# A change to a kernel

A Trainium2 kernel in raw Bass. Each change is traced through the code before it is run; then its result is given, and at the end why.

## The inputs

The reference program's inputs, by name, type and shape:

~~~text
x: float32 [3327, 128]
adj: float32 [3327, 3327]
L0_gnn_W: float32 [128, 128]
L0_gnn_b: float32 [128]
L1_gnn_cmt_weight: float32 [4096, 1]
L1_gnn_W: float32 [128, 128]
L1_gnn_a1: float32 [128, 1]
L1_gnn_a2: float32 [128, 1]
L2_gnn_node_weight: float32 [256, 128]
L2_gnn_node_bias: float32 [128]
L2_gnn_edge_weight: float32 [128, 128]
L2_gnn_edge_bias: float32 [128]
L3_gnn_gat_W: float32 [3, 128, 128]
L3_gnn_gat_a: float32 [3, 256, 1]
L3_gnn_edge_Wih: float32 [384, 128]
L3_gnn_edge_Whh: float32 [384, 128]
L3_gnn_edge_bih: float32 [384]
L3_gnn_edge_bhh: float32 [384]
L3_gnn_node_Wih: float32 [384, 128]
L3_gnn_node_Whh: float32 [384, 128]
L3_gnn_node_bih: float32 [384]
L3_gnn_node_bhh: float32 [384]
~~~

## The kernel

This version passes the check below. Parts that the changes do not touch are left out, as marked.

~~~python
from contextlib import ExitStack
import concourse.bass as bass
from concourse import mybir
from concourse.alu_op_type import AluOpType as ALU
ACT = mybir.ActivationFunctionType
AX = mybir.AxisListType
F32, BF16, F16, F8, I8, I32 = (mybir.dt.float32, mybir.dt.bfloat16, mybir.dt.float16, mybir.dt.float8e4,
                               mybir.dt.int8, mybir.dt.int32)
N, F = 3327, 128
P = 128
TILES = -(-N // P)
NP = TILES * P
GROUPS = TILES // 2
GW = 2 * P
CHUNKS = GROUPS
CW = 2 * GW
TURNED = 6
PLAIN = TILES - TURNED
# ... lines 19 to 25 stand in the diff
FAR = -1e30
MAX_WIDTH = 512
# ... lines 28 to 34 stand in the diff
WINDOWS = 14
HW_ = HEADS * WINDOWS
ROUND64 = 1.5 * 2.0 ** 23
SPAN = 40.0
def program(nc, d, out):
    ctx = ExitStack()
    with ctx:
        def sb(name, shape, dt=F32):
            return ctx.enter_context(nc.sbuf_tensor(name, shape, dt))
        def sem(name):
            return ctx.enter_context(nc.semaphore(name))
        x = sb("x", [P, TILES, F])
        y = sb("y", [P, TILES, F])
        xT = sb("xT", [P, NP])
        es = sb("es", [P, TILES, F])
        es_flat = es[:].rearrange("p t f -> p (t f)")
        shared = sb("shared", [P, NP])
        ring = sb("ring", [P, CHUNKS, CW])
        ring_flat = ring[:].rearrange("p c w -> p (c w)")
        arena = sb("arena", [P, TILES * NP // 4])
        def piece(space, at, width):
            return space[:, at:at + width]
        pos8 = arena[:].bitcast(F8).rearrange("p (t n) -> p t n", t=TILES)
        E = [piece(arena, k * NP, NP) for k in range(3)]
        rows = [piece(arena, 3 * NP, NP), piece(ring_flat, 0, NP), piece(ring_flat, NP, NP)]
        half_ = lambda space, k: space[:, k * NP // 2:(k + 1) * NP // 2].bitcast(BF16)
# ... lines 61 to 67 stand in the diff
        mbc_general = [piece(arena, k * NP, NP) for k in (3, 4)]
        turned_general = piece(arena, 5 * NP, NP)
# ... lines 70 to 72 left out
        WH_END = TILES * P // 2
        oh = piece(shared, WH_END, TILES * HW_ // 2).bitcast(BF16).rearrange("p (q c) -> p q c", c=WINDOWS)
# ... lines 75 to 90 stand in the diff
        gscr, g6 = (piece(bench, k * 6 * TILES, 6 * TILES).rearrange("p (t r) -> p t r", r=6) for k in range(2))
        hb = sb("hb", [P, 2, F])
        ident = sb("ident", [P, P])
        nid = sb("nid", [P, P])
        ones = sb("ones", [P, P])
        selE4 = sb("selE4", [P, 4, 2 * HEADS])
        selE = sb("selE", [P, 2 * HEADS])
        lone = sb("lone", [P, 1])
        others = sb("others", [P, 1])
        W1x = sb("W1x", [P, F + 1])
        W0 = sb("W0", [P, F])
        W1 = sb("W1", [P, F])
        ub_flat = ub[:].rearrange("p a n -> p (a n)")
        W1T = piece(ub_flat, 0, F)
        gWT = piece(ub_flat, F, HEADS * F).rearrange("p (k f) -> p k f", k=HEADS)
# ... lines 106 to 113 stand in the diff
        epsc = sb("epsc", [P, 1])
        padded = hb[:, 1, 0:64]
# ... lines 116 to 118 left out
        gru = sb("gru", [P, 4, G3])
        gb = sb("gb", [P, 2, 4, F])
# ... lines 121 to 125 left out
        rs, sd, D, dg, mn, fin, less_gap, rz = (cols[:, k, :] for k in range(8))
# ... lines 127 to 132 left out
        fm = few[:, 10:12]
        fr = sb("fr", [2, 4])
        row = sb("row", [1, 4])
        flag = sb("flag", [1, 4], I32)
# ... lines 137 to 150 left out
        ps = ctx.enter_context(nc.psum_tensor("ps", [P, 8, MAX_WIDTH], F32))
# ... lines 152 to 156 left out
        def Z0(par):
            return ps[:, (7, 0)[par], 0:GW].rearrange("p (a f) -> p a f", a=2)
        def GT(par):
            return ps[:, 4 + 2 * par:6 + 2 * par, :]
        V_kept = nc.dram_tensor("V_kept", [P, NP], F32, kind="Internal").ap()
# ... lines 162 to 191 stand in the diff
        root = sem("root")
        sd_done = sem("sd_done")
        D_done = sem("D_done")
        xs_done = sem("xs_done")
# ... lines 196 to 207 left out
        scored = sem("scored")
        scores_out = sem("scores_out")
# ... lines 210 to 217 stand in the diff
        exp1_part = sem("exp1_part")
        q1_part = sem("q1_part")
# ... lines 220 to 309 left out
        late_spaces = [one_space, LateCell(shared[:, NP // 2:NP // 2 + 8 * F], one_space),
                       LateCell(es_flat[:, 16 * F:24 * F], one_space)]
        LATE_AT = [3, 9, 15]
# ... lines 313 to 346 stand in the diff
        RP_ACT, FIRST = 5, 4
# ... lines 348 to 370 left out
        def either(eng, section, which, ready=None):
# ... lines 372 to 380 left out
        def ge(eng, s, value):
            if not isinstance(value, int) or value > 0:
                eng.wait_ge(s, value)
# ... lines 384 to 399 left out
        def _(sp):
            early = [(dst, d[name]) for dst, name in ((W0[:], "W0"), (W1[:], "W1"), (W1T, "W1T"), (a1, "a12"))]
# ... lines 402 to 404 left out
            for e in range(2):
                late += [(gb[:, e, 1:4].rearrange("p a f -> p (a f)"), d["gbi"][e:e + 1].to_broadcast([P, G3])),
# ... lines 407 to 445 stand in the diff
                sp.dma_start(dst, src).then_inc(late_in, 16)
            def layer2(general):
                if general:
                    for t in range(TILES):
# ... lines 450 to 454 left out
                        sp.dma_start(EL[0], d["adj"][t // 2, :, t % 2]).then_inc(gl_in, 16)
# ... lines 456 to 528 left out
        def _(pool):
# ... lines 530 to 594 left out
            def heads(general):
                if general:
                    return
                for n in range(HEADS * TILES):
                    t = n % TILES
                    pool.wait_ge(row_in[n % 3], (n // 3 + 1) * 16)
                    cut = row_at(n)[:, t * P:(t + 1) * P]
                    g_.tensor_tensor(cut, cut, nid[:], ALU.mult).then_inc(row_cut, 1)
            either(pool, heads, 2)
            for g in range(GROUPS):
                w = three_spaces[g % 3]
                pool.wait_ge(n_done, GROUPS + g + 1)
                g_.tensor_tensor(w.hm, x[:, 2 * g:2 * g + 2], w.n, ALU.subtract).then_inc(hm_done, 1)
        @block.scalar
        def _(act):
            A_ = nc.scalar.activation
            def copy_u(g):
                act.wait_ge(last_block, g // 2 + 1)
                ge(act, z_done, 2 + g - 1)
                A_(ub[:, g % 2, 0:GW], ps_flat[:, g * GW:(g + 1) * GW], ACT.Copy).then_inc(u_out, 1)
# ... lines 615 to 619 left out
            def roots(n, lo, hi):
                act.wait_ge(mv_done, n + 1)
                A_(std[:, lo:hi], var[:, lo:hi], ACT.Sqrt, bias=epsc[:], scale=1 / F).then_inc(root, 1)
            def turn_copy(n, b, bank, sums=None):
                o_, w = BLOCKS[b]
                act.wait_ge(turned, n + 1)
                if sums is None:
                    A_(xT[:, o_:o_ + w], ps[:, bank, 0:w], ACT.Copy).then_inc(xT_done, 1)
                    return
                real = min(w, N - o_)
                op = A_(xT[:, o_:o_ + real], ps[:, bank, 0:real], ACT.Copy, accum_out=sums[:, b:b + 1])
# ... lines 631 to 658 stand in the diff
                    dot(g - 3)
# ... lines 660 to 663 left out
            def row_scores(b):
                o_, w = BLOCKS[b]
                act.wait_ge(f1_done, b + 1)
                A_(rp[:, o_:o_ + w], ps[:, b, 0:w], ACT.Relu, bias=spans[:, 0:1]).then_inc(rp_done, 1)
            for b in range(NB):
                turn_copy(b, b, TURN1[b], xs7)
                if b == 2:
                    act.wait_ge(small, GAP_READY)
# ... lines 672 to 677 left out
            def layer2(general):
                if general:
                    for b, (o_, w) in enumerate(BLOCKS):
                        act.wait_ge(gl_mm, b + 1)
                        A_(shared[:, o_:o_ + w], ps[:, b, 0:w], ACT.Copy).then_inc(gl_bc, 1)
# ... lines 683 to 844 left out
            def node():
# ... lines 846 to 852 left out
                for g in range(GROUPS):
                    act.wait_ge(u7_done, g + 1)
                    ge(act, g3_done, GROUPS + g - 1)
                    A_(ub[:, g % 2, 0:GW], NU(g % 2), ACT.Copy, scale=1.0 / HEADS).then_inc(u7_out, 1)
# ... lines 857 to 864 left out
                act.wait_ge(small, OUT_READY)
                for t in range(OUT_VE, TILES):
                    A_(x[:, t], y[:, t], ACT.Identity, scale=rstd[:, t:t + 1], bias=diff[:, t:t + 1]).then_inc(x_rest, 1)
# ... lines 868 to 872 left out
        def _(pe):
            mm = nc.tensor.matmul
            pe.sem_inc(z_done, 2)
            pe.wait_ge(consts, CONSTS)
# ... lines 877 to 886 stand in the diff
                for tt in range(2):
                    last = mm(Z(par)[:, tt], lhsT=ub[:, par, tt * P:(tt + 1) * P], rhs=w, start=True, stop=True)
                last.then_inc(z_done, 1)
            def turn(first, before, banks):
                for b, (o_, w) in enumerate(BLOCKS):
                    pe.wait_ge(x_done, first + (o_ + w) // P)
                    if b >= len(banks):
                        pe.wait_ge(xT_done, before + b + 1 - len(banks))
# ... lines 895 to 949 stand in the diff
            keep_busy(3, xT[:, 0:MAX_WIDTH], 5)
            def spread_f1(b):
                o_, w = BLOCKS[b]
                pe.wait_ge(xT_done, b + 1)
                mm(ps[:, b, 0:w], lhsT=w12[:, 0:1].to_broadcast([P, P]), rhs=xT[:, o_:o_ + w], start=True, stop=True).then_inc(f1_done, 1)
            for b, (o_, w) in enumerate(BLOCKS):
# ... lines 956 to 958 left out
                for q in range(w // P):
                    last = nc.tensor.transpose(ps[:, TURN1[b], q * P:(q + 1) * P], x[:, o_ // P + q], ident[:])
# ... lines 961 to 970 stand in the diff
            def layer2(general):
                if general:
                    pe.wait_ge(gl_pre, 1)
                    mm(ps[:, 7, 0:P], lhsT=ones[:], rhs=hb[:, 0], start=True, stop=True).then_inc(gl_row, 1)
# ... lines 975 to 1028 left out
            def heads_vectors():
                pe.wait_ge(late_in, W_LATE)
# ... lines 1031 to 1037 stand in the diff
                        pe.wait_ge(u2_out, b + 1)
                        if negative:
                            pe.wait_ge(un_out, b + 1)
                        if b == 0:
                            pe.wait_ge(z_out, 2 + 2 * GROUPS)
                            pe.wait_ge(small, V6_READY)
                        ge(pe, z2_out, b - 1)
                        parts = [(ub, 0), (upb, 1)] + ([(unb, 2)] if negative else [])
                        for tt, t in enumerate(tiles_of(b)):
                            for k, (u, w) in enumerate(parts):
                                last = mm(ps[:, 6 + b % 2, tt * P:(tt + 1) * P], lhsT=u[:, b % 2, tt * P:(tt + 1) * P],
                                          rhs=W2[:, w], start=(k == 0), stop=(k == len(parts) - 1))
                        last.then_inc(z2_done, 1)
                    for n, b, t, o_, w in chunks():
# ... lines 1052 to 1063 left out
                        first, final = t == 0, t == TILES - 1
# ... lines 1065 to 1255 left out
                def node():
                    def node_gates(g):
# ... lines 1258 to 1264 left out
                        for tt in range(2):
# ... lines 1266 to 1269 left out
                            last = mm(gt[:, F:4 * F], lhsT=ut, rhs=gru[:, 2], start=False, stop=True)
                        last.then_inc(g3_done, 1)
                    for g in range(GROUPS):
# ... lines 1273 to 1275 left out
                        for tt in range(2):
                            last = nc.tensor.transpose(NU(g % 2)[:, tt * P:(tt + 1) * P], es[:, g * 2 + tt], ident[:])
# ... lines 1278 to 1297 left out
        def _(ve):
            v = nc.vector
            steps = [0]
            def step(ins):
                ins.then_inc(small, 1)
                steps[0] += 1
                ve.wait_ge(small, steps[0])
            ve.sem_inc(z_out, 2)
            step(v.memset(epsc[:], EPS))
# ... lines 1307 to 1313 stand in the diff
                step(v.tensor_tensor(W1x[:, 0:F], W1[:], ps[:, 7, P:2 * P], ALU.subtract))
# ... lines 1315 to 1321 stand in the diff
                step(v.tensor_tensor(gru[:, 3], gru[:, 3], ps[:, 6, P:P + G3], ALU.subtract))
                check(steps[0], V6_READY)
# ... lines 1324 to 1328 left out
                step(v.tensor_scalar(state_weights[:, G3:], state_weights[:, G3:], lone[:], None, ALU.mult))
                step(v.tensor_scalar(others[:], lone[:], -1.0, 1.0, ALU.mult, ALU.add))
# ... lines 1331 to 1337 stand in the diff
                step(v.tensor_scalar(w2_sum, w2_sum, -1.0, None, ALU.mult))
            def tile(a, t):
                return a[:, bass.ds(t, 1)].rearrange("p o f -> p (o f)")
            def column(a, t):
# ... lines 1342 to 1412 stand in the diff
                    op = v.bn_stats(stats[:, 2 * g + tt], y[:, 2 * g + tt])
# ... lines 1414 to 1434 left out
            def split_x(c):
                cut = slice(2 * c, 2 * c + 2)
                ve.wait_ge(x_done, TILES + 2 * c + 2)
                v.tensor_copy(x16[:, cut, 0], x[:, cut]).then_inc(x16_done, 1)
                ve.wait_ge(x16_done, 2 * c + 1)
                v.tensor_tensor(x16[:, cut, 1], x[:, cut], x16[:, cut, 0], ALU.subtract).then_inc(x16_done, 1)
            def column_scores(t):
# ... lines 1442 to 1448 left out
                    step(v.tensor_scalar(nf2, f2, -1.0, None, ALU.mult))
                if t == 5:
# ... lines 1451 to 1463 stand in the diff
                    v.tensor_scalar(flag[0:1, 1:2], row[0:1, 2:3], SPAN, None, ALU.is_le)
                    v.scalar_tensor_tensor(flag[0:1, BOTH:BOTH + 1], row[0:1, 2:3], SPAN, flag[0:1, 0:1], ALU.is_le,
                                           ALU.min).then_inc(flag_ready, 1)
# ... lines 1467 to 1955 left out
                node()
            either(ve, heads_and_node, 2)
def check(got, want):
    assert got == want, (got, want)
DIAG_READY = 3
W2_READY = 7
MIN_READY = 11
FM_READY = 19
FR_READY = 21
# ... lines 1965 to 1980 left out
def kernel(**inputs):
# ... lines 1982 to 1987 left out
    adj = np.pad(get("adj"), ((0, pad), (0, pad)))
    adjT = adj.T
# ... lines 1990 to 1992 left out
    arrays = {
# ... lines 1994 to 1999 stand in the diff
        "W1": get("L1_gnn_W"),
# ... lines 2001 to 2019 left out
~~~

## The check

Each version is built for the chip and then run in the instruction-level simulator with its race detector on. The run must end, and the outputs must be finite and agree with the reference within bounds. A version can fail by a data race, a semaphore race, a deadlock, NaN or inf, wrong values, a read of memory that it has not written, or a refusal by the build. The simulator fills memory that was never written with NaN and refuses most reads of bytes that still belong to an earlier tile.

## Change 1, to the kernel above

~~~diff
--- before.py
+++ after.py
@@ -19,7 +19,9 @@
 SC = TURNED * P
 MC = NP - SC
 PITCH = NP // 4
-NAT_STEPS = 24
+STRIP_TILES = TURNED
+TAIL = 3
+LAST_STEPS = TILES - TAIL
 HEADS = 3
 ALPHA = 0.2
 EPS = 1e-5
@@ -28,7 +30,6 @@
 BLOCKS = [(o, min(MAX_WIDTH, NP - o)) for o in range(0, NP, MAX_WIDTH)]
 NB = len(BLOCKS)
 BT = MAX_WIDTH // P
-HALF = 3 * MAX_WIDTH
 G3 = 3 * F
 VR = 6 * HEADS
 WIN = 128.0
@@ -61,7 +62,9 @@
         tops = [half_(shared, 0), half_(arena, 8), half_(arena, 9)]
         below = [half_(arena, 10 + k) for k in range(3)]
         UT = shared
-        nat = [shared[:], es_flat, xT[:], y[:].rearrange("p t f -> p (t f)")]
+        nat = [shared[:], xT[:]]
+        y_flat = y[:].rearrange("p t f -> p (t f)")
+        S = piece(y_flat, 0, MC)
         turned_tile = [piece(ring_flat, 0, NP), piece(ring_flat, NP, NP)]
         EL = [es_flat, turned_tile[1], turned_tile[0], shared[:]]
         rp = xT
@@ -75,16 +78,16 @@
         WS = WH_END + TILES * HW_ // 2
         T3, tw, dl, a0 = (piece(shared, WS + k * BT * HW_, BT * HW_) for k in range(4))
         ub = sb("ub", [P, 2, MAX_WIDTH])
-        thrown = sb("thrown", [P, NP])
+        spare = sb("spare", [P, MC + MC // 2])
+        trash = piece(spare, MC, MC // 2).bitcast(BF16)
         upb = piece(es_flat, 0, 2 * MAX_WIDTH).rearrange("p (a n) -> p a n", a=2)
         unb = piece(es_flat, 16 * F, 2 * MAX_WIDTH).rearrange("p (a n) -> p a n", a=2)
         binned = unb
         bench = sb("bench", [P, 4 * GW])
         stage = piece(bench, 2 * GW, 2 * GW).rearrange("p (a n) -> p a n", a=2)
-        w2_diag = piece(bench, 2 * GW, P)
-        scaled = piece(bench, 0, 4 * P).rearrange("p (a n) -> p a n", a=4)
+        scaled = piece(bench, 0, 8 * P).rearrange("p (a n) -> p a n", a=8)
         hb4 = piece(bench, 0, BT * F).rearrange("p (a f) -> p a f", a=BT)
-        summed0 = piece(bench, 2 * GW, BT * F).rearrange("p (a f) -> p a f", a=BT)
+        summed0 = piece(bench, GW, BT * F).rearrange("p (a f) -> p a f", a=BT)
         nm16 = piece(bench, 2 * GW, 2 * GW).bitcast(F16).rearrange("p (a n) -> p a n", a=2)[:, :, 0:MAX_WIDTH]
         Q78 = TILES * HEADS
         raw, e_, dd, idx, ctr, tt_, r1, r2, v_ = (piece(bench, k * Q78, Q78) for k in range(9))
@@ -106,8 +109,10 @@
         a1 = piece(ub_flat, 4 * F, 2)
         ga = piece(ub_flat, 4 * F + 2, 2 * HEADS).rearrange("p (k a) -> p k a", a=2)
         b2_two = piece(ub_flat, 5 * F, 2 * F).rearrange("p (k f) -> p k f", k=2)
+        quarters = piece(ub_flat, 5 * F, 2 * F).rearrange("p (k f) -> p k f", k=2)
+        w2_diag = piece(ub_flat, 7 * F, F)
         w2_row = hb[:, 1]
-        yw = piece(ring_flat, 0, NP).rearrange("p (t f) -> p t f", t=TILES)
+        yw = shared[:].rearrange("p (t f) -> p t f", t=TILES)
         w12 = sb("w12", [P, 2])
         W2 = sb("W2", [P, 3, F])
         gW = sb("gW", [P, HEADS, F])
@@ -162,30 +167,27 @@
         points_kept = nc.dram_tensor("points_kept", [HEADS, NP], BF16, kind="Internal").ap()
         weights_in = sem("weights_in")
         x_in = sem("x_in")
-        w2_spread = sem("w2_spread")
+        side_product = sem("side_product")
         yw_done = sem("yw_done")
         dot_done = sem("dot_done")
         gl_pre = sem("gl_pre")
         gl_row = sem("gl_row")
         late_in = sem("late_in")
         consts = sem("consts")
-        wprod = sem("wprod")
-        late_prod = sem("late_prod")
-        nat_in = [sem(f"nat_in{k}") for k in range(4)]
-        nat_used = sem("nat_used")
+        strips_in = [sem(f"strips_in{n}") for n in range(STRIP_TILES)]
+        nat_in = [sem("nat_in0"), sem("nat_in1")]
         pos_done = sem("pos_done")
-        tile_in = [sem("tile_in0"), sem("tile_in1")]
+        added = sem("added")
+        tile_in = [sem(f"tile_in{k}") for k in range(4)]
         tile_used = sem("tile_used")
-        rows_turned = sem("rows_turned")
-        last_half = sem("last_half")
-        strip_act = sem("strip_act")
-        strip_ve = sem("strip_ve")
+        kept_used = sem("kept_used")
+        quarter_out = sem("quarter_out")
+        row_total = sem("row_total")
         last_block = sem("last_block")
         summed = sem("summed")
         checked = sem("checked")
         diag_done = sem("diag_done")
         small = sem("small")
-        flag_row = sem("flag_row")
         flag_ready = sem("flag_ready")
         ring_in = [sem(f"ring_in{c}") for c in range(CHUNKS)]
         ring_free = sem("ring_free")
@@ -210,8 +212,6 @@
         picked = sem("picked")
         picked_out = sem("picked_out")
         f1_done = sem("f1_done")
-        span_turned = sem("span_turned")
-        span_spread = sem("span_spread")
         rp_done = sem("rp_done")
         rp_rest = sem("rp_rest")
         low1_part = sem("low1_part")
@@ -313,34 +313,36 @@
         three_spaces = [Cells(ring_flat[:, 16 * F * n:16 * F * (n + 1)]) for n in range(3)]
         state_weights = gb[:, 1].rearrange("p a f -> p (a f)")
         WEIGHTS_A_TILE, WEIGHTS_PE, WEIGHTS_VE = 4, 8, 9
+        W1_PRODUCTS, W2_SPREAD, FLAG_ROW, SPAN_TURNED, SPAN_SPREAD, LATE_PRODUCTS = range(1, 7)
         OUT_VE, OUT_MID = 14, 20
         CONSTS = 6 + 2 * WINDOWS
         W_EARLY, W_LATE = 16 * 5, 16 * 13
         gru_flat = gru[:].rearrange("p a f -> p (a f)")
         arena_rows = arena[:].rearrange("p (t w) -> p t w", t=TILES)
+        gb_flat = gb[:].rearrange("p e a f -> p (e a f)")
+        aside_strips = {0: piece(gru_flat, 0, SC), 22: piece(gru_flat, SC, SC), 1: piece(gb_flat, 0, SC), 2: piece(y_flat, MC, SC)}
         def strip(t):
-            return piece(gru_flat, 0, SC) if t == 0 else piece(arena, (t - 1) * PITCH, SC)
-        CUTS = [list(range(t, min(t + 4, TILES))) for t in range(1, TILES, 4)]
-        CUTS[-1].append(0)
-        CUT_ACT, CUT_VE = (0,), (1, 2, 3, 4, 5, 6)
+            if t in aside_strips:
+                return aside_strips[t]
+            return piece(spare, (t - 23) * SC, SC) if t > 22 else piece(arena, (t - 1) * PITCH, SC)
         below_zero = less_gap
-        def cut_bank(n, q):
-            return (n * len(CUTS) + q) % 8
-        def cut_copied(eng, c):
-            n, q = divmod(c, len(CUTS))
-            if q in CUT_ACT:
-                eng.wait_ge(strip_act, n * len(CUT_ACT) + CUT_ACT.index(q) + 1)
-            else:
-                eng.wait_ge(strip_ve, n * len(CUT_VE) + CUT_VE.index(q) + 1)
-        def strip_parts(n, q):
-            at = (TURNED - 1 - n) * P
-            full = [t for t in CUTS[q] if t]
-            source = ps[:, cut_bank(n, q), :].rearrange("p (a f) -> p a f", f=P)
-            yield arena_rows[:, full[0] - 1:full[-1], at:at + P], source[:, 0:len(full)]
-            if len(full) < len(CUTS[q]):
-                yield strip(0)[:, at:at + P], source[:, len(full)]
-        def scanned_until(s):
-            return min(TILES, TURNED + max(0, (s + 1) * PLAIN // NAT_STEPS))
+        tile_space = [piece(ring_flat, 0, MC), piece(ring_flat, NP, MC), piece(es_flat, 0, MC), piece(spare, 0, MC)]
+        SLOT = [(0, 1, 2)[s % 3] if s < 8 else (3, 2, 0, 1)[s % 4] for s in range(TILES)]
+        SLOT_BEFORE = [max((j for j in range(s) if SLOT[j] == SLOT[s]), default=None) for s in range(TILES)]
+        def tile_count(s):
+            return 16 * SLOT[:s + 1].count(SLOT[s])
+        def nat_width(t):
+            return min(t + 3, TILES) * P
+        def added_width(t):
+            return min(t - 2, PLAIN) * P
+        def total_count(n):
+            return 2 * n + 2 if n < STRIP_TILES else STRIP_TILES + n + 1
+        def tile_checked(s):
+            return s + 1 if s < STRIP_TILES else 2 * s + 1
+        def strip_checked(s):
+            return STRIP_TILES + s + 1 if s < STRIP_TILES else 2 * s + 2
+        def columns_added(t):
+            return TILES - (t + 3)
         R2 = 0
         R3 = R2 + NB * TILES
         RELU_TILES = list(range(2, TILES, 3))
@@ -407,39 +409,53 @@
                          (stage[:, e], d["gbh"][e:e + 1, F:].to_broadcast([P, 2 * F])),
                          (gb[:, e, 0], d["gbh"][e:e + 1, 0:F].to_broadcast([P, F]))]
             assert 16 * len(early) == W_EARLY and 16 * len(late) == W_LATE
+            def strip_load(n):
+                at = (TURNED - 1 - n) * P
+                src = d["adjC"][n]
+                ends = gru_flat[:, 0:2 * SC].rearrange("p (a w) -> p a w", a=2)
+                two = src.rearrange("p (a b) f -> p a b f", a=2)
+                for dst, src_ in ((arena_rows[:, 2:21, at:at + P], src[:, 3:22]),
+                                  (spare[:, 0:3 * SC].rearrange("p (a w) -> p a w", a=3)[:, :, at:at + P], src[:, 23:26]),
+                                  (ends[:, 0, at:at + P], src[:, 0]), (ends[:, 1, at:at + P], src[:, 22]),
+                                  (strip(1)[:, at:at + P], src[:, 1]), (strip(2)[:, at:at + P], src[:, 2])):
+                    sp.dma_start(dst, src_).then_inc(strips_in[n], 16)
             def nat_load(n):
-                if n >= 4:
-                    sp.wait_ge(nat_used, n - 3)
-                    sp.wait_ge(rows_turned, min(n - 3, TURNED) * len(CUTS))
-                    if n - 4 >= TURNED:
-                        sp.wait_ge(checked, n - 3 - TURNED)
-                    else:
-                        sp.wait_ge(summed, n - 3)
                 t = TILES - 1 - n
-                sp.dma_start(nat[n % 4], d["adj"][t // 2, :, t % 2]).then_inc(nat_in[n % 4], 16)
+                if n == STRIP_TILES + 1:
+                    sp.wait_ge(x_in, 32)
+                if n >= STRIP_TILES + 2:
+                    sp.wait_ge(diag_done, 2 * (n - 2) + 1)
+                sp.dma_start(nat[n % 2][:, 0:nat_width(t)], d["adj"][t // 2, :, t % 2, 0:nat_width(t)]).then_inc(nat_in[n % 2], 16)
             def tile_load(s):
-                cut = HALF if s == TILES - 1 else MC
-                sp.dma_start(turned_tile[s % 2][:, 0:cut], d["adjR"][TILES - 1 - s, :, 0:cut]).then_inc(tile_in[s % 2], 16)
-                if cut < MC:
-                    sp.dma_start(turned_tile[s % 2][:, cut:MC], d["adjR"][TILES - 1 - s, :, cut:MC]).then_inc(last_half, 16)
+                before = SLOT_BEFORE[s]
+                if s == 8:
+                    sp.wait_ge(kept_used, STRIP_TILES - 1)
+                    sp.wait_ge(checked, strip_checked(STRIP_TILES - 1))
+                    sp.wait_ge(pos_done, STRIP_TILES + 1)
+                if before is not None:
+                    sp.wait_ge(tile_used, before + 1)
+                    sp.wait_ge(checked, tile_checked(before))
+                    sp.wait_ge(pos_done, before + 1)
+                    sp.wait_ge(added, before + 1)
+                sp.dma_start(tile_space[SLOT[s]], d["adjR"][TILES - 1 - s, :, 0:MC]).then_inc(tile_in[SLOT[s]], 16)
             sp.sem_inc(ring_free, CHUNKS)
-            for n in range(4):
-                nat_load(n)
-            nat_load(4)
-            nat_load(5)
-            sp.dma_start(x[:], d["x"]).then_inc(x_in, 16)
+            strip_load(0)
+            sp.dma_start(x[:, PLAIN:], d["x"][:, PLAIN:]).then_inc(x_in, 16)
+            strip_load(1)
             tile_load(0)
+            strip_load(2)
             tile_load(1)
-            loaded = TURNED
-            for s in range(TILES):
-                if s >= 2:
-                    sp.wait_ge(tile_used, s - 1)
-                    sp.wait_ge(pos_done, s - 1)
-                    tile_load(s)
-                while loaded < min(TILES, scanned_until(s - 2) + (2, 2, 3)[s] if s < 3 else scanned_until(s - 2) + 4):
-                    nat_load(loaded)
-                    loaded += 1
-                for dst, src in early[WEIGHTS_A_TILE * (s - 2):WEIGHTS_A_TILE * (s - 1)] if s >= 2 else []:
+            strip_load(3)
+            tile_load(2)
+            strip_load(4)
+            strip_load(5)
+            tile_load(3)
+            sp.dma_start(x[:, 0:PLAIN], d["x"][:, 0:PLAIN]).then_inc(x_in, 16)
+            for s in range(4, TILES):
+                if s + 2 < TILES:
+                    nat_load(s + 2)
+                tile_load(s)
+                for dst, src in early[WEIGHTS_A_TILE * (s - 5):WEIGHTS_A_TILE * (s - 4)] if s >= 5 else []:
                     sp.dma_start(dst, src).then_inc(weights_in, 16)
             sp.wait_ge(y_done, GROUPS)
             for dst, src in late:
@@ -631,28 +647,56 @@
                 if real < w:
                     op = A_(xT[:, o_ + real:o_ + w], ps[:, bank, real:w], ACT.Copy)
                 op.then_inc(xT_done, 1)
+            def quarter_copy(n):
+                act.wait_ge(row_total, 2 * n + 1)
+                A_(quarters[:, n % 2], ps[:, 7, n % 2 * P:(n % 2 + 1) * P], ACT.Copy).then_inc(quarter_out, 1)
+            def row_root(n):
+                t = TILES - 1 - n
+                act.wait_ge(row_total, total_count(n))
+                total = ps[:, 7, 2 * P + 2 * t:2 * P + 2 * t + 1]
+                if n < STRIP_TILES:
+                    A_(sd[:, t:t + 1], total, ACT.Sqrt, bias=ones[:, 0:1], scale=1 / 32).then_inc(sd_done, 1)
+                else:
+                    act.wait_ge(summed, n - STRIP_TILES + 1)
+                    A_(sd[:, t:t + 1], total, ACT.Sqrt, bias=rs[:, t:t + 1]).then_inc(sd_done, 1)
             def row_sums(n):
                 t = TILES - 1 - n
-                act.wait_ge(nat_in[n % 4], (n // 4 + 1) * 16)
-                if n == 0:
-                    act.wait_ge(consts, 1)
-                if n > TURNED:
-                    act.wait_ge(checked, n - TURNED)
-                A_(thrown[:], nat[n % 4], ACT.Copy, accum_out=rs[:, t:t + 1]).then_inc(summed, 1)
-                act.wait_ge(summed, n + 1)
-                A_(sd[:, t:t + 1], rs[:, t:t + 1], ACT.Sqrt, bias=ones[:, 0:1]).then_inc(sd_done, 1)
-                if n >= TURNED:
-                    A_(thrown[:], nat[n % 4], ACT.Relu, scale=-1.0, accum_out=below_zero[:, t:t + 1]).then_inc(checked, 1)
-            def strip_copies(n):
-                for q in CUT_ACT:
-                    act.wait_ge(rows_turned, n * len(CUTS) + q + 1)
-                    for dst, src in strip_parts(n, q):
-                        op = A_(dst, src, ACT.Copy)
-                    op.then_inc(strip_act, 1)
-            for n in range(TILES):
-                row_sums(n)
-                if n < TURNED:
-                    strip_copies(n)
+                act.wait_ge(nat_in[n % 2], (n - STRIP_TILES) // 2 * 16 + 16)
+                part = nat[n % 2][:, 0:nat_width(t)]
+                A_(part, part, ACT.Copy, accum_out=rs[:, t:t + 1]).then_inc(summed, 1)
+            def tile_check(s):
+                t = TILES - 1 - s
+                act.wait_ge(tile_in[SLOT[s]], tile_count(s))
+                ge(act, checked, tile_checked(s) - 1)
+                A_(trash, tile_space[SLOT[s]], ACT.Relu, scale=-1.0, accum_out=below_zero[:, t:t + 1]).then_inc(checked, 1)
+            def strip_check(s):
+                t = TILES - 1 - s
+                act.wait_ge(checked, strip_checked(s) - 1)
+                A_(trash[:, 0:SC], strip(t), ACT.Relu, scale=-1.0, accum_out=mn[:, t:t + 1]).then_inc(checked, 1)
+            act.wait_ge(consts, 1)
+            quarter_copy(0)
+            row_root(0)
+            quarter_copy(1)
+            row_root(1)
+            tile_check(0)
+            for s in range(1, STRIP_TILES - 1):
+                quarter_copy(s + 1)
+                row_root(s + 1)
+                if s == STRIP_TILES - 2:
+                    row_sums(s + 2)
+                    row_root(s + 2)
+                tile_check(s)
+            for s in range(STRIP_TILES - 1, TILES):
+                if s + 2 < TILES:
+                    row_sums(s + 2)
+                    row_root(s + 2)
+                tile_check(s)
+                if s == STRIP_TILES - 1:
+                    for n in range(STRIP_TILES):
+                        act.wait_ge(strips_in[n], 96)
+                        strip_check(n)
+                else:
+                    strip_check(s)
             for g in range(GROUPS):
                 copy_u(g)
                 if g >= 3:
@@ -877,10 +921,10 @@
             def weight_products():
                 pe.wait_ge(weights_in, W_EARLY)
                 mm(ps[:, 7, 0:2], lhsT=W1T, rhs=a1, start=True, stop=True)
-                mm(ps[:, 7, P:2 * P], lhsT=lone[:].to_broadcast([P, P]), rhs=W1[:], start=True, stop=True).then_inc(wprod, 1)
+                mm(ps[:, 7, P:2 * P], lhsT=lone[:].to_broadcast([P, P]), rhs=W1[:], start=True, stop=True).then_inc(side_product, 1)
             def spread_w2():
                 pe.wait_ge(small, DIAG_READY)
-                mm(ps[:, 7, 3 * P:4 * P], lhsT=ones[:], rhs=w2_diag, start=True, stop=True).then_inc(w2_spread, 1)
+                mm(ps[:, 7, 3 * P:4 * P], lhsT=ones[:], rhs=w2_diag, start=True, stop=True).then_inc(side_product, 1)
             def product(seq, g, par, w, Z):
                 pe.wait_ge(u_out, seq * GROUPS + g + 1)
                 pe.wait_ge(z_out, seq * GROUPS + g + (2 if is_(g, 0) else 1))
@@ -895,55 +939,78 @@
                     for q in range(w // P):
                         last = nc.tensor.transpose(ps[:, banks[b % len(banks)], q * P:(q + 1) * P], x[:, o_ // P + q], ident[:])
                     last.then_inc(turned, 1)
-            def turn_rows(n):
-                pe.wait_ge(nat_in[n % 4], (n // 4 + 1) * 16)
-                for q, tiles in enumerate(CUTS):
-                    c = n * len(CUTS) + q
-                    if c >= 8:
-                        cut_copied(pe, c - 8)
-                    for k, t in enumerate(tiles):
-                        last = nc.tensor.transpose(ps[:, cut_bank(n, q), k * P:(k + 1) * P], nat[n % 4][:, t * P:(t + 1) * P], ident[:])
-                    last.then_inc(rows_turned, 1)
-            for n in range(TURNED):
-                turn_rows(n)
-            pe.wait_ge(strip_act, TURNED * len(CUT_ACT))
-            pe.wait_ge(strip_ve, TURNED * len(CUT_VE))
-            for s in range(TILES):
+            def quarter_sums(n):
+                at = (TURNED - 1 - n) * P
+                pe.wait_ge(strips_in[n], 96)
+                ge(pe, quarter_out, n - 1)
+                for q in range(TILES):
+                    part = 32 * (q % 4)
+                    last = mm(ps[part:part + 32, 7, n % 2 * P:(n % 2 + 1) * P], lhsT=ones[:, 0:32], rhs=strip(q)[:, at:at + P],
+                              start=(q < 4), stop=(q >= TILES - 4))
+                last.then_inc(row_total, 1)
+            def total(n):
+                t = TILES - 1 - n
+                if n < STRIP_TILES:
+                    pe.wait_ge(quarter_out, n + 1)
+                    rows_ = quarters[:, n % 2]
+                else:
+                    pe.wait_ge(added, columns_added(t))
+                    rows_ = S[:, t * P:(t + 1) * P]
+                mm(ps[:, 7, 2 * P + 2 * t:2 * P + 2 * t + 2], lhsT=rows_, rhs=ones[:, 0:2], start=True, stop=True).then_inc(row_total, 1)
+            def column(s, b, start=False, stop=False):
                 t = TILES - 1 - s
-                first, final = s == 0, s == TILES - 1
+                o_, w = BLOCKS[b]
+                at = t % BT * P
+                def itself():
+                    mm(ps[:, b, at:at + P], lhsT=scaled[:, s % 8], rhs=ident[:], start=False, stop=False)
+                if not start and t // BT == b:
+                    itself()
+                moving = strip(t)[:, o_ - MC:o_ - MC + w] if o_ >= MC else tile_space[SLOT[s]][:, o_:o_ + w]
+                op = mm(ps[:, b, 0:w], lhsT=scaled[:, s % 8], rhs=moving, start=start, stop=stop)
+                if start and t // BT == b:
+                    itself()
+                return op
+            quarter_sums(0)
+            total(0)
+            quarter_sums(1)
+            for s in range(LAST_STEPS):
+                if s < STRIP_TILES - 1 and s:
+                    quarter_sums(s + 1)
                 if s == WEIGHTS_PE:
                     weight_products()
                 if s == WEIGHTS_VE + 3:
                     spread_w2()
+                if s == STRIP_TILES - 1:
+                    for k in range(STRIP_TILES - 1):
+                        column(k, 5, start=(k == 0)).then_inc(kept_used, 1)
                 pe.wait_ge(xs_done, s + 1)
-                if final:
+                for k, b in enumerate((6, 0, 1, 2, 3, 4) if s < STRIP_TILES - 1 else (5, 6, 0, 1, 2, 3, 4)):
+                    if b == 0:
+                        pe.wait_ge(tile_in[SLOT[s]], tile_count(s))
+                    op = column(s, b, start=(s == 0))
+                    if b == 4:
+                        op.then_inc(tile_used, 1)
+                    if k == 2:
+                        if s < STRIP_TILES - 1:
+                            total(s + 1)
+                        if s >= STRIP_TILES - 2:
+                            total(s + 2)
+                    if k == 5 and s == LAST_STEPS - 1:
+                        total(s + 3)
+            for b in range(NB):
+                for s in range(LAST_STEPS, TILES):
+                    if b == 0:
+                        pe.wait_ge(xs_done, s + 1)
+                        pe.wait_ge(tile_in[SLOT[s]], tile_count(s))
+                    op = column(s, b, stop=(s == TILES - 1))
+                op.then_inc(last_block, 1)
+                if b == 0:
                     pe.wait_ge(small, MIN_READY)
-                    mm(ps[0:1, 7, 2 * P:3 * P], lhsT=fin[:, 0:1], rhs=ident[:], start=True, stop=True).then_inc(flag_row, 1)
-                for b in (0, 1, 2, 3, 4, 5, 6) if final else (5, 6, 0, 1, 2, 3, 4):
-                    o_, w = BLOCKS[b]
-                    at = t % BT * P
-                    def itself():
-                        mm(ps[:, b, at:at + P], lhsT=scaled[:, s % 4], rhs=ident[:], start=False, stop=False)
-                    if b == 0:
-                        pe.wait_ge(tile_in[s % 2], (s // 2 + 1) * 16)
-                    if final and o_ == HALF:
-                        pe.wait_ge(last_half, 16)
-                    if not first and t // BT == b:
-                        itself()
-                    moving = strip(t)[:, o_ - MC:o_ - MC + w] if o_ >= MC else turned_tile[s % 2][:, o_:o_ + w]
-                    op = mm(ps[:, b, 0:w], lhsT=scaled[:, s % 4], rhs=moving, start=first, stop=final)
-                    if final:
-                        op.then_inc(last_block, 1)
-                    elif b == 4:
-                        op.then_inc(tile_used, 1)
-                    if first and t // BT == b:
-                        itself()
-                    if final and b:
-                        if b == 1:
-                            pe.wait_ge(flag_ready, 1)
-                        product(0, b - 1, (b - 1) % 2, W0[:], Z0)
-            for g in range(NB - 1, GROUPS):
-                product(0, g, g % 2, W0[:], Z0)
+                    mm(ps[0:1, 7, 2 * P:3 * P], lhsT=fin[:, 0:1], rhs=ident[:], start=True, stop=True).then_inc(side_product, 1)
+                if b:
+                    for g in (2 * b - 2, 2 * b - 1):
+                        product(0, g, g % 2, W0[:], Z0)
+            product(0, GROUPS - 1, (GROUPS - 1) % 2, W0[:], Z0)
             def keep_busy(bank, rhs, times):
                 for _ in range(times):
                     mm(ps[:, bank, :], lhsT=ident[:], rhs=rhs, start=True, stop=True)
@@ -961,10 +1028,10 @@
                 last.then_inc(turned, 1)
                 if b == 1:
                     pe.wait_ge(small, FM_READY)
-                    nc.tensor.transpose(ps[0:2, 7, P:2 * P], fm, ident[:]).then_inc(span_turned, 1)
+                    nc.tensor.transpose(ps[0:2, 7, P:2 * P], fm, ident[:]).then_inc(side_product, 1)
                 if b == 2:
                     pe.wait_ge(small, FR_READY)
-                    mm(ps[:, 7, 2 * P:2 * P + 2], lhsT=ones[0:2, :], rhs=fr[:, 2:4], start=True, stop=True).then_inc(span_spread, 1)
+                    mm(ps[:, 7, 2 * P:2 * P + 2], lhsT=ones[0:2, :], rhs=fr[:, 2:4], start=True, stop=True).then_inc(side_product, 1)
                 if b:
                     spread_f1(b - 1)
             spread_f1(NB - 1)
@@ -1031,7 +1098,7 @@
                 pe.wait_ge(z_out, 2 + 2 * GROUPS)
                 for k in range(HEADS):
                     mm(ps[:, 6, 2 * k:2 * k + 2], lhsT=gWT[:, k], rhs=ga[:, k], start=True, stop=True)
-                mm(ps[:, 6, P:P + G3], lhsT=lone[:].to_broadcast([P, P]), rhs=gru[:, 3], start=True, stop=True).then_inc(late_prod, 1)
+                mm(ps[:, 6, P:P + G3], lhsT=lone[:].to_broadcast([P, P]), rhs=gru[:, 3], start=True, stop=True).then_inc(side_product, 1)
             def after_layer2(negative):
                 def layer3(negative):
                     def product3(b):
@@ -1307,7 +1374,7 @@
             ve.wait_ge(consts, CONSTS)
             def weight_steps():
                 ve.wait_ge(weights_in, W_EARLY)
-                ve.wait_ge(wprod, 1)
+                ve.wait_ge(side_product, W1_PRODUCTS)
                 step(v.tensor_copy(w12[:], ps[:, 7, 0:2]))
                 step(v.tensor_scalar(w2_diag, ident[:], w12[:, 1:2], None, ALU.mult))
                 check(steps[0], DIAG_READY)
@@ -1315,7 +1382,7 @@
                 step(v.tensor_copy(W1x[:, F:F + 1], lone[:]))
                 step(v.tensor_reduce(selE[:], selE4[:].rearrange("p a q -> p q a"), AX.X, ALU.add))
             def late_steps():
-                ve.wait_ge(late_prod, 1)
+                ve.wait_ge(side_product, LATE_PRODUCTS)
                 step(v.memset(padded, 0.0))
                 v.tensor_copy(some[:, 0:HEADS], selE[:, 0:HEADS])
                 step(v.tensor_copy(v6[:, 0:2 * HEADS].rearrange("p (a k) -> p a k", a=2), ps[:, 6, 0:2 * HEADS].rearrange("p (k a) -> p a k", a=2)))
@@ -1331,7 +1398,7 @@
                 step(v.tensor_copy(ident16, ident[:]))
                 check(steps[0], LATE_READY)
             def w2_steps():
-                ve.wait_ge(w2_spread, 1)
+                ve.wait_ge(side_product, W2_SPREAD)
                 step(v.tensor_copy(w2_row, ps[:, 7, 3 * P:4 * P]))
                 check(steps[0], W2_READY)
                 step(v.tensor_reduce(w2_sum, w2_row, AX.X, ALU.add))
@@ -1342,71 +1409,85 @@
                 return a[:, bass.ds(t, 1)]
             def column2(a, g):
                 return a[:, bass.ds(g * 2, 2)]
-            def scale(s):
-                t = TILES - 1 - s
-                ve.wait_ge(sd_done, s + 1)
+            def scale(n):
+                t = TILES - 1 - n
+                if n == 0:
+                    ve.wait_ge(x_in, 16)
+                if n == STRIP_TILES:
+                    ve.wait_ge(x_in, 32)
+                if n == 8:
+                    ve.wait_ge(kept_used, STRIP_TILES - 1)
+                ge(ve, tile_used, n - 7)
+                ve.wait_ge(sd_done, n + 1)
                 v.reciprocal(D[:, t:t + 1], sd[:, t:t + 1]).then_inc(D_done, 1)
-                ve.wait_ge(D_done, s + 1)
-                if s >= 4:
-                    ve.wait_ge(tile_used, s - 3)
-                v.tensor_scalar(scaled[:, s % 4], x[:, t], D[:, t:t + 1], None, ALU.mult).then_inc(xs_done, 1)
+                ve.wait_ge(D_done, n + 1)
+                v.tensor_scalar(scaled[:, n % 8], x[:, t], D[:, t:t + 1], None, ALU.mult).then_inc(xs_done, 1)
             def scan(n):
                 t = TILES - 1 - n
-                ve.wait_ge(nat_in[n % 4], (n // 4 + 1) * 16)
-                ge(ve, diag_done, n)
-                v.tensor_tensor(hb[:, 0], nat[n % 4][:, t * P:(t + 1) * P], ident[:], ALU.mult).then_inc(nat_used, 1)
-                ve.wait_ge(nat_used, n + 1)
+                if n < STRIP_TILES:
+                    ve.wait_ge(strips_in[n], 96)
+                    own = strip(t)[:, t * P - MC:(t + 1) * P - MC]
+                else:
+                    ve.wait_ge(summed, n - STRIP_TILES + 1)
+                    own = nat[n % 2][:, t * P:(t + 1) * P]
+                ge(ve, diag_done, 2 * n)
+                v.tensor_tensor(hb[:, 0], own, ident[:], ALU.mult).then_inc(diag_done, 1)
+                ve.wait_ge(diag_done, 2 * n + 1)
                 v.tensor_reduce(dg[:, t:t + 1], hb[:, 0], AX.X, ALU.add).then_inc(diag_done, 1)
-            def strip_copies(n):
-                for q in CUT_VE:
-                    ve.wait_ge(rows_turned, n * len(CUTS) + q + 1)
-                    for dst, src in strip_parts(n, q):
-                        op = v.tensor_copy(dst, src)
-                    op.then_inc(strip_ve, 1)
-            def pattern(s):
+            def tile_pattern(s):
                 t = TILES - 1 - s
-                ge(ve, tile_used, s)
-                if s == TILES - 1:
-                    ve.wait_ge(flag_row, 1)
-                    step(v.tensor_reduce(row[0:1, 0:1], ps[0:1, 7, 2 * P:3 * P], AX.X, ALU.min))
-                    v.tensor_scalar(flag[0:1, 0:1], row[0:1, 0:1], 0.0, None, ALU.is_ge).then_inc(flag_ready, 1)
+                if s >= STRIP_TILES - 1:
+                    ge(ve, tile_used, min(s, LAST_STEPS))
+                    ve.wait_ge(kept_used, STRIP_TILES - 1)
+                    ve.wait_ge(checked, strip_checked(max(s, STRIP_TILES) - 1))
+                ve.wait_ge(tile_in[SLOT[s]], tile_count(s))
+                v.tensor_scalar(pos8[:, t, 0:MC], tile_space[SLOT[s]], 0.0, None, ALU.is_gt, saturate=False).then_inc(pos_done, 1)
+            def strip_pattern(s):
+                t = TILES - 1 - s
+                v.tensor_scalar(pos8[:, t, MC:], strip(t), 0.0, None, ALU.is_gt, saturate=False)
+            def add_column(s):
+                t = TILES - 1 - s
+                if t < 3:
+                    ve.sem_inc(added, 1)
+                    return
+                w = added_width(t)
+                ge(ve, added, s)
                 if s == 0:
-                    ve.wait_ge(strip_act, TURNED * len(CUT_ACT))
-                    ve.wait_ge(strip_ve, TURNED * len(CUT_VE))
-                for q in ([t] if s == 0 else []) + ([t - 1] if t else []):
-                    v.tensor_reduce(mn[:, q:q + 1], strip(q), AX.X, ALU.min)
-                v.tensor_scalar(pos8[:, t, MC:], strip(t), 0.0, None, ALU.is_gt, saturate=False)
-                ve.wait_ge(tile_in[s % 2], (s // 2 + 1) * 16)
-                cut = HALF if s == TILES - 1 else MC
-                op = v.tensor_scalar(pos8[:, t, 0:cut], turned_tile[s % 2][:, 0:cut], 0.0, None, ALU.is_gt, saturate=False)
-                if cut < MC:
-                    ve.wait_ge(last_half, 16)
-                    op = v.tensor_scalar(pos8[:, t, cut:MC], turned_tile[s % 2][:, cut:MC], 0.0, None, ALU.is_gt, saturate=False)
-                op.then_inc(pos_done, 1)
-            for n in range(TURNED):
-                scan(n)
-                strip_copies(n)
-            ve.wait_ge(x_in, 16)
-            for s in range(4):
-                scale(s)
+                    v.tensor_scalar(S, tile_space[SLOT[s]], lone[:], None, ALU.add).then_inc(added, 1)
+                else:
+                    v.tensor_tensor(S[:, 0:w], S[:, 0:w], tile_space[SLOT[s]][:, 0:w], ALU.add).then_inc(added, 1)
+            scale(0)
             for s in range(TILES):
-                if 4 <= s + 1 < TILES:
+                if s == STRIP_TILES - 1:
+                    for n in range(STRIP_TILES):
+                        strip_pattern(n)
+                if s >= STRIP_TILES:
+                    strip_pattern(s)
+                tile_pattern(s)
+                if s < STRIP_TILES - 1:
                     scale(s + 1)
-                for n in range(scanned_until(s - 1), scanned_until(s)):
-                    scan(n)
-                pattern(s)
+                add_column(s)
+                if s < STRIP_TILES:
+                    scan(s)
+                if STRIP_TILES - 2 <= s < TILES - 2:
+                    scan(s + 2)
+                    if s < LAST_STEPS:
+                        scale(s + 2)
+                    if s == LAST_STEPS - 1:
+                        scale(s + 3)
                 if s == WEIGHTS_VE:
                     weight_steps()
                 if s == WEIGHTS_VE + 4:
                     w2_steps()
-                if s == TILES - 2:
-                    ve.wait_ge(diag_done, TILES)
-                    ve.wait_ge(checked, PLAIN)
-                    ve.wait_ge(pos_done, TILES - 1)
-                    v.tensor_reduce(fin[:, 0:1], mn[:, :], AX.X, ALU.min)
-                    step(v.tensor_reduce(fin[:, 1:2], below_zero[:, 0:PLAIN], AX.X, ALU.max))
-                    step(v.scalar_tensor_tensor(fin[:, 0:1], fin[:, 1:2], -1.0, fin[:, 0:1], ALU.mult, ALU.min))
-                    check(steps[0], MIN_READY)
+            ve.wait_ge(diag_done, 2 * TILES)
+            ve.wait_ge(checked, strip_checked(TILES - 1))
+            v.tensor_reduce(fin[:, 0:1], mn[:, :], AX.X, ALU.max)
+            step(v.tensor_reduce(fin[:, 1:2], below_zero[:, :], AX.X, ALU.max))
+            step(v.scalar_tensor_tensor(fin[:, 0:1], fin[:, 1:2], -1.0, fin[:, 0:1], ALU.mult, ALU.subtract))
+            check(steps[0], MIN_READY)
+            ve.wait_ge(side_product, FLAG_ROW)
+            step(v.tensor_reduce(row[0:1, 0:1], ps[0:1, 7, 2 * P:3 * P], AX.X, ALU.min))
+            v.tensor_scalar(flag[0:1, 0:1], row[0:1, 0:1], 0.0, None, ALU.is_ge).then_inc(flag_ready, 1)
             def statistics0(g):
                 ve.wait_ge(y_done, g + 1)
                 for tt in range(2):
@@ -1451,13 +1532,13 @@
                     step(v.tensor_reduce(fm[:, 1:2], nf2, AX.X, ALU.max))
                     check(steps[0], FM_READY)
                 if t == 9:
-                    ve.wait_ge(span_turned, 1)
+                    ve.wait_ge(side_product, SPAN_TURNED)
                     step(v.tensor_reduce(fr[:, 0:1], ps[0:2, 7, P:2 * P], AX.X, ALU.max))
                 if t == 10:
                     step(v.tensor_scalar(fr[:, 2:4], ident[0:2, 0:2], fr[:, 0:1], None, ALU.mult))
                     check(steps[0], FR_READY)
                 if t == 15:
-                    ve.wait_ge(span_spread, 1)
+                    ve.wait_ge(side_product, SPAN_SPREAD)
                     step(v.tensor_copy(spans, ps[:, 7, 2 * P:2 * P + 2]))
                 if t == 16:
                     step(v.tensor_tensor(row[0:1, 2:3], spans[0:1, 0:1], spans[0:1, 1:2], ALU.add))
@@ -1994,6 +2075,7 @@
         "adj": adj.reshape(GROUPS, 2, P, NP).transpose(0, 2, 1, 3),
         "adjB": wide.reshape(TILES, P, NB, MAX_WIDTH).transpose(2, 0, 1, 3),
         "adjR": adjT.reshape(TILES, P, NP),
+        "adjC": adjT.reshape(TILES, P, TILES, P)[:, :, :PLAIN - 1:-1].transpose(2, 1, 0, 3),
         "x": xin.reshape(TILES, P, F).transpose(1, 0, 2),
         "W0": get("L0_gnn_W"),
         "b0": get("L0_gnn_b")[None],
~~~

### Trace

1. The hunks, in order.
   - Constants: NAT_STEPS and HALF go; STRIP_TILES=6, TAIL=3, LAST_STEPS=23 come in.
   - Buffers: `nat` becomes `shared` and `xT`. `S` and strip 2 lie in `y`. `spare` replaces `thrown`. `scaled` gets 8 slots. `quarters` and `w2_diag` lie in `ub`.
   - Semaphores: `side_product`, `strips_in`, `added`, `kept_used`, `quarter_out` and `row_total` are new. `diag_done` now counts two per scan.
   - Helpers: `aside_strips`, `SLOT`, `tile_count`, `total_count`, `tile_checked` and `columns_added` are new.
   - SP: new `strip_load`, `nat_load`, `tile_load` and their order.
   - ACT: `quarter_copy`, `row_root`, `row_sums`, and the checks of tiles and strips.
   - PE: `quarter_sums`, `total`, `column`, a three-step tail, and products after blocks. The `flag_ready` wait goes.
   - VE: `scale`, `scan`, the patterns, `add_column`, and the final minimum. Host: `adjC`.

2. Sizes. TILES=26, NP=3328, PLAIN=20, SC=768, MC=2560. `gru` has 1536 columns, exactly strips 0 and 22. `gb` has 1024, enough for strip 1. `y` holds S in 0:2560 and strip 2 in 2560:3328. `spare` has 3840 columns: strips 23 to 25 fill 0:2304, and `trash` starts at 2560. `ub` has 1024: `quarters` takes 640:896 and `w2_diag` 896:1024. `bench` has 1024, which is 8 slots of 128. All fit.

3. Strip loads. `src[:, 3:22]` has 19 tiles and `arena_rows[:, 2:21]` has 19 rows. Six DMAs of 16 give the 96 awaited on `strips_in[n]`. In `adjC`, n=0 is column tile 25, put at column 640 of the strip, which fits `at = (TURNED - 1 - n) * P`.

4. Can pos8 overwrite a live strip? pos8 row t starts at arena column 832t, where strip t+1 lies for strips 3 to 21. Rows 25 to 21 (s=0 to 4) touch none. From s=5, `tile_pattern` waits for `kept_used` 5 and `checked` 12, and six `strip_pattern` calls stand ahead of it. Closed.

5. Is `x_in` >= 16 met by a mixture of the two x DMAs? The second follows `tile_load(3)`, which waits for `tile_used` 1. That needs `xs_done` 1, so `scale(0)` has already passed the wait for 16. Closed.

6. Row sums. For t=19 the natural load covers column tiles 0 to 21, and `columns_added(19)`=4 covers 22 to 25. `lone` adds the 1 once. For strips, the 32 repeated rows are undone by `scale=1 / 32`. `total_count(5)`=12 and `total_count(6)`=13 fit the PE order Q5, T5, T6. The values agree.

7. Can `ve.sem_inc(added, 1)` at s=23 stand in for the add at s=22? At s=22 VE also runs `scale(25)`, which waits for `sd_done` 26. That needs `total(25)`, which waits for `added` 23, so the add has finished before the raw increments begin. No substitution is possible.

8. Bank 7. PE runs `total(0)` and then `quarter_sums(1)`, whose `ge(pe, quarter_out, n - 1)` asks for 0. ACT reads `total(0)` from the same bank in `row_root(0)` at that time, and nothing orders the two. The removed wait on `flag_ready` similarly leaves VE's read of the flag row beside `product(0, 0)`, which writes bank 7. The Trainium skill's PSUM page says that two engines in one bank and quadrant collide even at disjoint columns. These are possible collisions, dependent on timing.

9. `scan`, with its own counter:
   `ge(ve, diag_done, 2 * n)`, then an op with `.then_inc(diag_done, 1)`, then `ve.wait_ge(diag_done, 2 * n + 1)`, then a second op with `.then_inc(diag_done, 1)`.
   scan(0) starts at 0 and leaves 2. scan(1) needs 2 and leaves 4. The scheme holds only if the scans run in the order of n.

10. In what order does the VE loop call them? `if s < STRIP_TILES: scan(s)` gives scan(0) to scan(5) at s=0 to 5. `if STRIP_TILES - 2 <= s < TILES - 2: scan(s + 2)` begins at s=4.
    - s=0: scan(0), counter 2.
    - s=3: scan(3), counter 8.
    - s=4: scan(4), counter 10, then scan(6).
    - s=5: scan(5), then scan(7).

    The order is therefore 0, 1, 2, 3, 4, 6, 5, 7.

11. Does scan(6) pass? It first waits for `summed` 1, which ACT gives after `row_sums(6)`. It then executes `ge(ve, diag_done, 12)`. The value is 10, from five scans of two increments. The missing two come from scan(5), at s=5, behind this wait on the same engine. The `ge` helper emits a real wait for any positive value.

12. Could something else raise `diag_done`? The printed increments are only the two in `scan`. The closing `ve.wait_ge(diag_done, 2 * TILES)` asks for 52, which is 26 scans times two, so the design has no further source. The counter stays at 10.

13. What hangs with it. VE never reaches `scale(6)`, which follows scan(6) at s=4. `xs_done` stops at 6, since `scale(5)` ran earlier at s=4. PE stops at s=6 waiting for `xs_done` 7. SP stops at `nat_load(8)`, waiting for `diag_done` 13. No engine can release VE.

14. Could the start stop earlier? ACT copies quarters 0 and 1 and computes both roots. PE needs `quarter_out` 2 for `total(1)`, and it is given. SP's `tile_load(3)` needs counts of 1 from step 0, all reachable. `total(6)` needs `added` 4, reached at VE s=3. The run gets as far as scan(6).

15. Weighing. The same-bank accesses of step 8 depend on timing and on how strictly banks are watched. The self-wait of VE at s=4 is met on every schedule: 12 is wanted, 10 is there, and the supplier stands behind the wait. The forecast is a deadlock.

Verdict before the run: it deadlocks (chance of passing: 2 in 100).

### Result

The version failed with a data race.

~~~text
PsumBankConflict: PSUM bank conflict (core 0): PE WRITE(ps) and the earlier Activation READ(ps) both use PSUM bank 7, partitions 0-31, and nothing orders them: the earlier instruction is Activation instruction #2 and engine PE is only synchronized with Activation instructions through #1.
Prior Instruction I-2242 : ACT Activation wait:S[row_total]>=2 out=[dt.float32@cols_set+51:[[416, 128], [1, 1]]] in=[dt.float32@ps_set+3890:[[4096, 128], [1, 1]], dt.float32@ones_set:[[128, 128], [1, 1]], 0.03125, 0] func=ActivationFunctionType.Sqrt  update:S[sd_done]++1
Current Instruction I-3822 :  PE Matmult wait:S[strips_in1]>=96 out=[dt.float32@ps_set+3712:[[4096, 32], [1, 128]]] in=[dt.float32@gru_set+512:[[1536, 128], [1, 128]], dt.float32@ones_set:[[128, 128], [1, 32]]] start_tensor_calc=True stop_tensor_calc=False tile_size=(128, 32) tile_position=(0, 0) 
~~~

## Trying a fix

Step 8 found this: I-2242 is `row_root(0)`, ACT instruction #2; I-3822 is the first matmul of `quarter_sums(1)`, while PE has seen ACT only through #1. Every handover of bank 7 needs order. Steps 9 to 11 found the scan deadlock hidden behind it.

~~~diff
--- before.py
+++ after.py
@@ -943,5 +943,5 @@
                 at = (TURNED - 1 - n) * P
                 pe.wait_ge(strips_in[n], 96)
-                ge(pe, quarter_out, n - 1)
+                ge(pe, sd_done, n)
                 for q in range(TILES):
                     part = 32 * (q % 4)
@@ -955,4 +955,9 @@
                     rows_ = quarters[:, n % 2]
                 else:
+                    pe.wait_ge(sd_done, n)
+                    if n == WEIGHTS_VE + 3:
+                        pe.wait_ge(small, DIAG_READY + 1)
+                    if n == WEIGHTS_VE + 7:
+                        pe.wait_ge(small, W2_READY)
                     pe.wait_ge(added, columns_added(t))
                     rows_ = S[:, t * P:(t + 1) * P]
@@ -978,6 +983,8 @@
                     quarter_sums(s + 1)
                 if s == WEIGHTS_PE:
+                    pe.wait_ge(sd_done, s + 2)
                     weight_products()
                 if s == WEIGHTS_VE + 3:
+                    pe.wait_ge(sd_done, s + 2)
                     spread_w2()
                 if s == STRIP_TILES - 1:
@@ -1009,4 +1016,6 @@
                     mm(ps[0:1, 7, 2 * P:3 * P], lhsT=fin[:, 0:1], rhs=ident[:], start=True, stop=True).then_inc(side_product, 1)
                 if b:
+                    if b == 1:
+                        pe.wait_ge(flag_ready, 1)
                     for g in (2 * b - 2, 2 * b - 1):
                         product(0, g, g % 2, W0[:], Z0)
@@ -1459,4 +1468,6 @@
             scale(0)
             for s in range(TILES):
+                if s >= STRIP_TILES - 1:
+                    ve.wait_ge(checked, strip_checked(max(s, STRIP_TILES) - 1))
                 if s == STRIP_TILES - 1:
                     for n in range(STRIP_TILES):
@@ -1468,6 +1479,8 @@
                     scale(s + 1)
                 add_column(s)
-                if s < STRIP_TILES:
+                if s < STRIP_TILES - 1:
                     scan(s)
+                if s == STRIP_TILES - 2:
+                    scan(s + 1)
                 if STRIP_TILES - 2 <= s < TILES - 2:
                     scan(s + 2)
~~~

PE now waits for the last root, or for VE's reads through `small` and `flag_ready`, before it writes bank 7 again. Scans run 0 to 25 in order. `strip_pattern` also waits for ACT's check of the strip that it overwrites, a race that step 4 missed. Each awaited count comes from work that needs no later PE step, so no cycle is seen. The main risk is another unordered pair in left-out lines. Chance of passing: 73 in 100.

The patched version failed with a data race.

~~~text
RaceCondition: Single-core race (core 0)
WRITE(arena) without proper synchronization with prior op READ(arena) which is DVE instruction #44, but this WRITE is only synchronized with DVE instructions through #38.
Prior Instruction I-16876 : DVE TensorScalarPtr out=[dt.float8e4@arena_set+72448:[[86528, 128], [1, 768]]] in=[dt.float32@arena_set+16640:[[21632, 128], [1, 768]], 0] op0=AluOpType.is_gt reverse0=False op1=AluOpType.bypass reverse1=False apply_transpose=False is_tensor_scalar_addr=False is_scalar_tensor_tensor=False is_tensor_tensor_scan=False negate_second_output=False 
[cut]
~~~

### A second try, on top of the first

The bank 7 conflict is gone, and the run passed the place where scan(6) hung. Another fault shows, which the first patch fell short of. I-16876 is DVE instruction #44: its input at arena 16640 is `strip(21)`, its output at 72448 is the tail of pos8 row 21, so it is `strip_pattern(4)`. The rest is cut; the write after it is most likely `strip_pattern(5)` on the same engine. Row 20's tail covers arena columns 17280 to 17471, and `strip(21)` ends at 17407. VE has waited only through #38, and the `checked` wait covers ACT's reads alone. `tile_pattern(5)` overwrites the front of the same strip. A self-wait must stand between. Running patterns 0 to 4 after scan(5), ahead of scan(6), supplies one without a new counter; `strip_pattern(5)` stays at s=5.

~~~diff
--- before.py
+++ after.py
@@ -1470,8 +1470,4 @@
                 if s >= STRIP_TILES - 1:
                     ve.wait_ge(checked, strip_checked(max(s, STRIP_TILES) - 1))
-                if s == STRIP_TILES - 1:
-                    for n in range(STRIP_TILES):
-                        strip_pattern(n)
-                if s >= STRIP_TILES:
                     strip_pattern(s)
                 tile_pattern(s)
@@ -1483,4 +1479,6 @@
                 if s == STRIP_TILES - 2:
                     scan(s + 1)
+                    for n in range(STRIP_TILES - 1):
+                        strip_pattern(n)
                 if STRIP_TILES - 2 <= s < TILES - 2:
                     scan(s + 2)
~~~

At s=4 the scans 0 to 5 have waited for all six strip loads, and the tails of rows 25 to 21 lie above every strip in `arena`. scan(6) and `scale(6)` then wait on their own increments, so VE is ordered behind `strip_pattern(4)` before s=5 writes row 20. From s=6 the scan and scale of the preceding step do the same. No count changes. The risk left is a further same-engine or left-out pair. Chance of passing: 77 in 100.

The patched version passed the check.

The run confirms the order in bank 7, the order of the scans and the self-waits behind `strip_pattern(4)`; no hunk was tested alone, nor was a chip run. The patch cures the faults and keeps the change. It gives up PE's overlap with roots and VE's reads. "From s=6 the scan and scale" is too wide: step 23 has no scale and step 24 neither, but rows 1 and 0 cover no live strip.

## Why change 1 failed

The simulator wants order between any two engines in one bank and partition range. Before the change the Sqrt read `rs` in SBUF, `cut_copied` guarded each bank's reuse, and `flag_ready` stood before the first product.

The second rule: an engine's write over bytes that an earlier compute instruction of its own read needs a wait that is ordered behind that read, such as one on its own later count, or an explicit drain. Formerly self-waits stood between the `pattern` calls, those of `scan` or `scale` for all but the last pair; the change called six in a row.

A chip can be harmed by the first fault. The Trainium skill's PSUM page says that a TensorE write and a ScalarE read in one bank and quadrant at once collide even at disjoint columns, with error 1004 and wrong reads. Whether they meet in time depends on when `strips_in1` reaches 96 (not run). For the second fault, VE's own write after its own read, no harm on a chip is shown here.

The trace in hindsight. Step 8 named the exact pair, but step 15 ranked it below the deadlock because such accesses "depend on timing". Missing order is certain: `ge` at 0 gives no wait. Step 14 asked only whether the start could stop, not whether a race comes first. This one lies at the second quarter sum, while VE blocks only at s=4.

The deadlock of steps 9 to 13 holds on paper (not run alone). The patched version removes it by calling `scan(s + 1)` at s=4 before scan(6), and closes step 8's `flag_ready` gap at b=1.

Step 4 closed falsely. It took the `strip_pattern` calls ahead of the `checked` wait as harmless. `strip_pattern(5)` writes over the last 128 words of strip 21, which VE has just read (the second run names that read; the writing instruction is cut from its message and is inferred from the code), and which ACT's `strip_check(4)` may still read (that pair not run). PE's read of those words is already ordered, through `total(6)` and `scale(6)`. From s=7, `strip_pattern(s)` likewise ran ahead of any wait for ACT's `strip_check(s - 1)`, up to s=22.

To carry over. When small results of several engines are packed into one PSUM bank, list, before each new access by one engine, the earlier accesses of the bank by the others, and find a wait that orders it behind them, noting first trips where the wait count is 0. Where a buffer is written over its own source, do the same for reads by the writing engine itself. An unordered pair met early ranks above a deadlock met later.
